# A change to a kernel

A Trainium2 kernel in raw Bass. Each change is traced through the code before it is run; then its result is given, and at the end why.

## The inputs

From the reference program:

~~~python
kernel_name = 'mk_macaron_d1_jaxref_r8_aeec90'
_drawn_inputs = setup_inputs
def setup_inputs(seed: int=0):
    np.random.seed(seed)
    _w = jnp.asarray
    def _L0_attn_setup():
        import jax, jax.numpy as jnp
        import numpy as np
        B, L, D, P = (4, 512, 128, 32)
        EPS = 1e-08
        def _feature_map(x):
            return jax.nn.elu(x) + 1.0
        key = jax.random.key(seed)
        kx, kq, kk, kv, kp = jax.random.split(key, 5)
        x = jax.random.normal(kx, (B, L, D), dtype=jnp.float32)
        scale = 1.0 / np.sqrt(D)
        Wq = jax.random.uniform(kq, (D, D), jnp.float32, -scale, scale)
        Wk = jax.random.uniform(kk, (D, D), jnp.float32, -scale, scale)
        Wv = jax.random.uniform(kv, (D, D), jnp.float32, -scale, scale)
        g = jax.random.normal(kp, (D, P), dtype=jnp.float32)
        proj, _ = jnp.linalg.qr(g, mode='reduced')
        return {'x': x, 'Wq': Wq, 'Wk': Wk, 'Wv': Wv, 'proj': proj}
    _L0_attn_in = _L0_attn_setup()
    def _L0_ffn_setup():
        import jax, jax.numpy as jnp
        import numpy as np
        D_MODEL = 128
        D_FF = 512
        N_EXPERTS = 4
        key = jax.random.key(seed)
        ks = jax.random.split(key, 8)
        s_in = 1.0 / np.sqrt(D_MODEL)
        s_ff = 1.0 / np.sqrt(D_FF)
        x = jax.random.normal(ks[0], (4, 256, D_MODEL), dtype=jnp.float32)
        W1 = jax.random.uniform(ks[1], (N_EXPERTS, D_MODEL, D_FF), jnp.float32, -s_in, s_in)
        b1 = jax.random.uniform(ks[2], (N_EXPERTS, D_FF), jnp.float32, -s_in, s_in)
        W2 = jax.random.uniform(ks[3], (N_EXPERTS, D_FF, D_MODEL), jnp.float32, -s_ff, s_ff)
        b2 = jax.random.uniform(ks[4], (N_EXPERTS, D_MODEL), jnp.float32, -s_ff, s_ff)
        Wg = jax.random.uniform(ks[5], (D_MODEL, N_EXPERTS), jnp.float32, -s_in, s_in)
        bg = jax.random.uniform(ks[6], (N_EXPERTS,), jnp.float32, -s_in, s_in)
        return {'x': x, 'W1': W1, 'b1': b1, 'W2': W2, 'b2': b2, 'Wg': Wg, 'bg': bg}
    _L0_ffn_in = _L0_ffn_setup()
    _d = {'L0_attn_x': _L0_attn_in['x'], 'L0_attn_Wq': _L0_attn_in['Wq'], 'L0_attn_Wk': _L0_attn_in['Wk'], 'L0_attn_Wv': _L0_attn_in['Wv'], 'L0_attn_proj': _L0_attn_in['proj'], 'L0_ffn_W1': _L0_ffn_in['W1'], 'L0_ffn_b1': _L0_ffn_in['b1'], 'L0_ffn_W2': _L0_ffn_in['W2'], 'L0_ffn_b2': _L0_ffn_in['b2'], 'L0_ffn_Wg': _L0_ffn_in['Wg'], 'L0_ffn_bg': _L0_ffn_in['bg']}
    _x0 = _d['L0_attn_x']
    _d['L0_attn_x'] = jax.random.normal(jax.random.fold_in(jax.random.key(seed), 1), (2, 2048, 128), dtype=_x0.dtype)
    del _x0
    return _d
def setup_inputs(seed=0):
    import zlib
    import numpy as np
    out = dict(_drawn_inputs(seed))
    spreads = {}
    factors = {}
    for name, (base, spread) in spreads.items():
        noise = np.random.default_rng([zlib.crc32(name.encode()), seed]).standard_normal(out[name].shape)
        drawn = base * np.exp(spread * noise) if base else spread * noise
        out[name] = jnp.asarray(drawn.astype(out[name].dtype))
    for name, factor in factors.items():
        out[name] = (out[name] * factor).astype(out[name].dtype)
    return out
~~~

## The kernel

This version passes the check below. Parts that the changes do not touch are left out, as marked.

~~~python
import concourse.bass as bass
from concourse import mybir
from contextlib import ExitStack
import itertools
class Stage:
    def __init__(self, sem):
        self.sem = sem
    def done(self, instruction):
        instruction.then_inc(self.sem, 1)
def need(eng, stage, j):
    if j >= 0:
        eng.wait_ge(stage.sem, j + 1)
class Chain:
    def __init__(self, eng, sem):
        self.eng, self.sem, self.n = eng, sem, 0
    def did(self, instruction, wait=True):
# ... lines 17 to 20 left out
def build(nc, x, wq, wk, wv, proj, w1, b1, w2, b2, wg, bg, out):
    f32, bf16, i32 = mybir.dt.float32, mybir.dt.bfloat16, mybir.dt.int32
    ALU, ACT, AX = mybir.AluOpType, mybir.ActivationFunctionType, mybir.AxisListType
    P = 128
    B, L, D = x.shape
    NE, _, F = w1.shape
    R = proj.shape[1]
    NC = F // P
    T = L // P
    V = T + NE - 1
    GS = 4
    NG = T // GS
    SW = F + NC + D
    WG = 96
# ... lines 35 to 37 left out
    BANK = 512
# ... lines 39 to 41 left out
    assert D == P and B == 2 and T % GS == 0 and GS * R == P and NE * T <= 256
# ... lines 43 to 48 left out
    with ExitStack() as ctx:
        def sb(name, shape, dt=f32):
            return ctx.enter_context(nc.sbuf_tensor(name, shape, dt))
        def several(name, shape, n, dt=f32):
            return [sb(f"{name}{i}", shape, dt) for i in range(n)]
        def sem(name):
            return ctx.enter_context(nc.semaphore(name))
# ... lines 56 to 66 left out
        Pr = sb("Pr", [P, R])
# ... lines 68 to 77 left out
        lane_b = sb("lane_b", [P, P], bf16)
# ... lines 79 to 85 left out
        blocks = sb("blocks", [P, GS])
        same = sb("same", [P, P])
# ... lines 88 to 99 left out
        ST1 = several("ST1_", [P, T, 6], B)
        MV1 = several("MV1_", [P, T, 2], B)
        VE1 = several("VE1_", [P, T], B)
        RS1 = several("RS1_", [P, T], B)
        VE2 = several("VE2_", [P, T], B)
        xTs = several("xTs", [P, GS * P], 2)
        KQ = several("KQ", [P, 2, T * R], B)
# ... lines 107 to 113 stand in the diff
        QT = sb("QT", [P, NG * P])
        DEN = sb("DEN", [P, T])
        DENE = sb("DENE", [P, T])
        Z = sb("Z", [P, T])
        lgm, lg, eq, pref, wh, wh3 = (sb(n, [P, NE, T]) for n in ("lgm", "lg", "eq", "pref", "wh", "wh3"))
        top, first, pos = (sb(n, [P, T]) for n in ("top", "first", "pos"))
        hot = sb("hot", [P, NE, T], bf16)
        cum = sb("cum", [P, NE * T])
        pos_i, tile_i, slot_i = (sb(n, [P, T], i32) for n in ("pos_i", "tile_i", "slot_i"))
        nslot, one = sb("nslot", [P, T]), sb("one", [P, 1])
# ... lines 124 to 126 left out
        SL = sb("SL", [P, T, P], bf16)
# ... lines 128 to 139 left out
        S1, S2 = several_psum(ctx, nc, "S", 2, BANK, f32)
# ... lines 141 to 152 left out
        rt = stages("rt", "lgn lgm a1 hot cnt cb neg sl away sla inv tab visit src")
        ffn = stages("ffn", "norm xT xTs up hT down res out")
        sd = stages("sd", "xT xTs mm")
        la = stages("la", "ve rstd kq exp kr z part parts gt gts kv kvs qT qTs")
# ... lines 157 to 159 left out
            return 2 * f + b
        def g_rows(f, b):
            return (G0, G1)[f][b]
        def row(f, b, t, lo=0, n=D):
            return g_rows(f, b)[:, t * RW + lo:t * RW + lo + n]
        def cols(b, lo, n, c):
            return G0[b][:, :].rearrange("p (t c) -> p t c", c=RW)[:, lo:lo + n, c]
# ... lines 167 to 173 stand in the diff
        def group(ph, j):
            return ph * len(GROUPS) + j
        def group_of_tile(k):
            ph, t = divmod(k, T)
            return group(ph, max(j for j, (first, _) in enumerate(GROUPS) if first <= t))
        def norms_of(ph, v):
            def at(p):
                return NORM_EARLY if p in (1, 2) else NORM_LATE
            return ([(ph, t) for t in range(T) if at(ph)[t] == v and (ph, v) != (0, 0)] +
                    [(ph + 1, t) for t in range(T) if ph + 1 < 2 * B and at(ph + 1)[t] + V == v])
        def tau(ph, t):
            return ph * T + t
        def full(s):
            return V <= s < 3 * V and 4 <= s % V < 12
        def need_res(eng, s):
            need(eng, ffn["res"], sum(not full(i) for i in range(s + 1)) - 1)
        def hots_of(r):
            return NG - 1
        def far_hots(r, g):
            return sum(NG - hots_of(i) for i in range(r)) + g - hots_of(r)
        def need_hots(eng, r, g):
            if g < hots_of(r):
                need(eng, rt["sl"], sum(hots_of(i) for i in range(r)) + g)
            else:
                need(eng, rt["sla"], far_hots(r, g))
        def chunk_ahead(s, lead):
            ph, v = divmod(s + lead, V)
            return (ph, v) if ph < 2 * B and v % CHUNK == 0 else None
        def loaded(eng, table, ph, lo, unit):
            f, b = divmod(ph, 2)
            _, values = nc.values_load_multi_w_load_instructions(
                table[f][b][0:1, lo:lo + CHUNK], engines=[eng.engine], min_val=0, max_val=(NE - 1) * unit,
                skip_runtime_bounds_check_because="DVE keeps experts within 0..NE-1 and tiles within 0..T-1")
# ... lines 207 to 220 stand in the diff
            H = T // 2
            w1_v = W1[:, :].rearrange("p (e k) -> p e k", e=NE)
            w2_v = W2[:, :].rearrange("p (c e d) -> p e c d", e=NE, d=D)
            def load_x(b, i):
                n = T // XN[b]
                eng.dma_start(X0[b][:, i * n:(i + 1) * n, :], x_b[b][:, i * n:(i + 1) * n, :]).then_inc(s_x[b][i], 16)
            def load_w2(e):
# ... lines 228 to 240 left out
            eng.dma_start(w1_v[:, :, F + NC:SW], b2.unsqueeze(0).to_broadcast([P, NE, D])).then_inc(s_w["b2"], 16)
# ... lines 242 to 254 left out
            def copy_slab(s):
                ph, v = divmod(s, V)
                if v % CHUNK == (s == 1):
                    need(eng, rt["visit"], ph)
                    v -= v % CHUNK
                    offs.update({ph * V + v + i: e for i, e in enumerate(loaded(eng, v_slab, ph, v, SW))})
# ... lines 261 to 272 left out
            for s in range(2 * B * V):
                ph, v = divmod(s, V)
                if s + SLAB_LEAD < 2 * B * V:
# ... lines 276 to 283 left out
        def _(eng):
# ... lines 285 to 289 left out
            eng.memset(blocks[:, :], 1.0).then_inc(s_const, 1)
# ... lines 291 to 296 left out
            eng.affine_select(out=blocks[:, :], in_=blocks[:, :], compare_op=ALU.is_ge, fill=0.0, base=0,
                              pattern=[[-R, GS]], channel_multiplier=1).then_inc(s_const, 1)
# ... lines 299 to 303 left out
            eng.affine_select(out=blocks[:, :], in_=blocks[:, :], compare_op=ALU.is_ge, fill=0.0, base=R - 1,
                              pattern=[[R, GS]], channel_multiplier=-1).then_inc(s_const, 1)
# ... lines 306 to 309 left out
            for i in range(GS):
                eng.wait_ge(s_same, i + 1)
                eng.affine_select(out=same[:, :].rearrange("p (c r) -> p c r", r=R),
                                  in_=same[:, :].rearrange("p (c r) -> p c r", r=R), compare_op=ALU.not_equal, fill=1.0,
                                  base=-i * R, pattern=[[0, GS], [-1, R]], channel_multiplier=1).then_inc(s_same, 1)
# ... lines 315 to 318 left out
            def pow_la(b, g):
                lo, hi = g * GS, (g + 1) * GS
                need(eng, la["ve"], b * NG + g)
                la["rstd"].done(eng.tensor_tensor(RS1[b][:, lo:hi], VE1[b][:, lo:hi], neghalf[:, lo:hi], ALU.pow))
            def pow_lb(b, g):
                lo, hi = g * GS, (g + 1) * GS
                need(eng, lb["ve"], b * NG + g)
                lb["rstd"].done(eng.tensor_tensor(cols(b, lo, GS, D + 1), VE2[b][:, lo:hi], neghalf[:, lo:hi], ALU.pow))
            issued = Stage(s_issued)
            count = itertools.count()
            def rested(columns):
                k = next(count)
                need(eng, issued, k - 1)
                if k:
                    eng.memset(rest[:, 0:columns], 0.0)
            def gather(f, b, t, second=False, columns=4 * P):
                if second:
                    next(count)
                else:
                    rested(columns)
                if t == 0:
                    need(eng, rt["src"], ph_of(f, b))
                    if f == 0:
                        eng.wait_ge(s_rows0[b], 64)
                    else:
                        eng.wait_ge(s_rows1[b], 16 * NG)
                eng.indirect_dma_start(out=row(f, b, t, 0, RW), out_offset=None, in_=(rows0, rows1)[f][b],
                                       in_offset=bass.IndirectOffsetOnAxis(ap=src[f][b][:, t:t + 1], axis=0),
                                       engine_sem=issued.sem)\
                   .then_inc(s_gather[b][t], 16)
            def scatter(b, t, second=False, columns=4 * P):
                if second:
                    next(count)
                else:
                    rested(columns)
                need(eng, ffn["out"], ph_of(1, b) * V + t + NE - 1)
                index = G1[b][:, t * RW + D + 2:t * RW + D + 3].bitcast(i32)
                eng.indirect_dma_start(out=out_rows, out_offset=bass.IndirectOffsetOnAxis(ap=index, axis=0),
                                       in_=row(1, b, t), in_offset=None, engine_sem=issued.sem).then_inc(s_scatter, 16)
            def begun(s):
                need(eng, ffn["out"], s - 1)
            def midway(s):
                need(eng, ffn["up"], min(s + UP_LEAD, 2 * B * V - 1))
            def attention_pow(ph, v):
# ... lines 363 to 370 stand in the diff
                need(eng, rt["a1"], r)
                need(eng, rt["inv"], r - 1)
                eng.tensor_tensor(AV[:, :, 1, :], A1[:, :, :], lane_f[:, 0:T].unsqueeze(2).to_broadcast([P, T, T]), ALU.mult)\
                   .then_inc(s_av, 1)
            def gather_first(f, b, s, k):
                gather(f, b, 3 * k // 2)
                if k % 2:
# ... lines 378 to 386 stand in the diff
            for t in range(EARLY0):
                gather(0, 0, t)
            for v in range(V):
                s = v
                begun(s)
                if v in (1, 2):
                    pow_front(1, v - 1)
                if v + EARLY0 < T:
                    gather(0, 0, v + EARLY0, second=v in (1, 2))
                if v == HOT0 + 2:
                    place_tiles(1)
                if v >= FIRST0:
                    gather(0, 1, v - FIRST0)
# ... lines 400 to 419 stand in the diff
                attention_pow(2, v)
                for t in SCATTERS.get(v, ()):
                    scatter(0, t)
                if v == HOT1 + 1:
                    place_tiles(3)
# ... lines 425 to 437 stand in the diff
            chain = Chain(eng, s_dve)
            did = chain.did
            eng.wait_ge(s_const, 17)
            eng.memset(ones_b[:, :], 1.0).then_inc(s_constd, 1)
            eng.memset(zeros[:, :], 0.0).then_inc(s_constd, 1)
            eng.memset(Wkq[:, 2 * R + NE:WG], 0.0).then_inc(s_constd, 1)
            eng.tensor_copy(below_b[:, :], below[:, :]).then_inc(s_constd, 1)
            eng.tensor_copy(lane_b[:, :], lane_i[:, :]).then_inc(s_constd, 1)
# ... lines 446 to 456 left out
            def front_variance(b, h):
                lo, hi = h * T // 2, (h + 1) * T // 2
                S = ST0[b]
                did(eng.tensor_tensor(rb_[:, lo:hi], S[:, lo:hi, 1], S[:, lo:hi, 4], ALU.subtract), False)
                did(eng.tensor_tensor(rc[:, lo:hi], S[:, lo:hi, 2], S[:, lo:hi, 5], ALU.add), False)
                did(eng.tensor_tensor(ra[:, lo:hi], S[:, lo:hi, 1], S[:, lo:hi, 4], ALU.add))
                did(eng.tensor_tensor(rd[:, lo:hi], rb_[:, lo:hi], rb_[:, lo:hi], ALU.mult), False)
                did(eng.tensor_scalar(MR0[b][:, lo:hi, 0], ra[:, lo:hi], 0.5, None, ALU.mult), False)
                did(eng.tensor_scalar(re[:, lo:hi], rc[:, lo:hi], 1.0 / D, EPS_LN, ALU.mult, ALU.add))
                ln0["ve"].done(eng.scalar_tensor_tensor(out=VE0[b][:, lo:hi], in0=rd[:, lo:hi], scalar=0.25,
                                                        in1=re[:, lo:hi], op0=ALU.mult, op1=ALU.add))
            def split_b2(step):
# ... lines 469 to 475 left out
                if step == 3:
                    did(eng.tensor_tensor(B2l[:, :], B2f[:, :], B2m[:, :], ALU.subtract), False)
                    did(eng.tensor_scalar(B2h[:, :], B2h[:, :], ident[0:3, 0:1], None, ALU.mult))
                if step == 4:
                    did(eng.scalar_tensor_tensor(out=B2m[:, :], in0=B2m[:, :], scalar=ident[0:3, 1:2], in1=B2h[:, :],
                                                 op0=ALU.mult, op1=ALU.add))
                if step == 5:
                    eng.scalar_tensor_tensor(out=B2s[0:3, :], in0=B2l[:, :], scalar=ident[0:3, 2:3], in1=B2m[:, :],
                                             op0=ALU.mult, op1=ALU.add).then_inc(s_foldd, 1)
# ... lines 485 to 487 left out
            def center_qkv():
                eng.wait_ge(s_w["w3"], 48)
                did(eng.tensor_reduce(W3m[:, :], W3[:, :, :], AX.X, ALU.add))
                eng.scalar_tensor_tensor(out=W3[:, :, :], in0=W3m[:, :].unsqueeze(2).to_broadcast([P, 3, D]),
                                         scalar=-1.0 / D, in1=W3[:, :, :], op0=ALU.mult, op1=ALU.add)\
                   .then_inc(s_foldd, 1)
            def folded():
                eng.wait_ge(s_fold, 2)
                eng.tensor_copy(Wkq[:, 0:2 * R], TR[:, 0:2 * R]).then_inc(s_foldd, 1)
# ... lines 497 to 499 left out
                eng.tensor_copy(Wkq[:, 2 * R:2 * R + NE], Wg[:, 0:NE]).then_inc(s_foldd, 1)
            def te(a):
                return a[:, :, :].rearrange("p e t -> p t e")
            def over_e(a):
                return a[:, :].unsqueeze(1).to_broadcast([P, NE, T])
            def route_hot(f, b):
                ph = ph_of(f, b)
                if f == 0:
                    need(eng, fr["mm"], b * NG + NG - 1)
                    need(eng, ln0["rstd"], 2 * b + 1)
                    logits, rstd = S1[:, 0:NE * T].rearrange("p (t e) -> p e t", e=NE), MR0[b][:, :, 1]
                else:
                    need(eng, lb["num"], b * NG + NG - 1)
                    rt["lgn"].done(eng.tensor_tensor(lgn[:, :, :], S2[:, 256:256 + NE * T].rearrange("p (t e) -> p e t", e=NE),
                                                     LGX[b][:, :, :].rearrange("p t e -> p e t"), ALU.add))
# ... lines 515 to 517 left out
                rt["lgm"].done(eng.tensor_tensor(lgm[:, :, :], logits, rstd.unsqueeze(1).to_broadcast([P, NE, T]), ALU.mult))
                need(eng, rt["lgm"], ph)
                did(eng.tensor_tensor(lg[:, :, :], lgm[:, :, :], Bg[:, :].unsqueeze(2).to_broadcast([P, NE, T]), ALU.add))
                did(eng.tensor_reduce(top[:, :], te(lg), AX.X, ALU.max))
                did(eng.tensor_tensor(eq[:, :, :], lg[:, :, :], over_e(top), ALU.is_ge))
                did(eng.scalar_tensor_tensor(out=pref[:, :, :], in0=eq[:, :, :], scalar=-8.0, in1=exp_no[:, :, :],
                                             op0=ALU.mult, op1=ALU.add))
                did(eng.tensor_reduce(first[:, :], te(pref), AX.X, ALU.min))
                rt["hot"].done(eng.tensor_tensor(hot[:, :, :], pref[:, :, :], over_e(first), ALU.is_equal))
            def route_slots(f, b):
                ph = ph_of(f, b)
                need(eng, rt["cnt"], ph)
                did(eng.tensor_tensor_scan(cum[:, :], S2[:, 0:NE * T], zeros[:, :], 0.0, ALU.add, ALU.add))
                c3 = cum[:, :].rearrange("p (e t) -> p e t", e=NE)
                rt["cb"].done(eng.tensor_tensor(wh[:, :, :], c3, S2[:, 256:256 + NE * T].rearrange("p (e t) -> p e t", e=NE),
                                                ALU.add))
                need(eng, rt["cb"], ph)
                did(eng.tensor_tensor(wh3[:, :, :], wh[:, :, :], hot[:, :, :], ALU.mult), False)
                did(eng.tensor_copy(end_i[:, :], c3[:, 0:NE - 1, T - 1]))
                did(eng.tensor_reduce(pos[:, :], te(wh3), AX.X, ALU.add), False)
                did(eng.tensor_scalar(flo_i[:, :], end_i[:, :], 7, None, ALU.arith_shift_right))
                did(eng.tensor_copy(pos_i[:, :], pos[:, :]))
                did(eng.tensor_scalar(tile_i[:, :], pos_i[:, :], 7, None, ALU.arith_shift_right), False)
                did(eng.tensor_scalar(slot_i[:, :], pos_i[:, :], P - 1, None, ALU.bitwise_and))
                rt["neg"].done(eng.tensor_scalar(nslot[:, :], slot_i[:, :], -1.0, None, ALU.mult))
                eng.wait_ge(s_av, 2 * ph)
# ... lines 544 to 553 stand in the diff
                                             op1=ALU.add))
                over_v = [P, NE - 1, VW]
                did(eng.tensor_tensor(ge[:, :, :], lane_f[:, :].unsqueeze(1).to_broadcast(over_v),
                                      vis[:, :].unsqueeze(2).to_broadcast(over_v), ALU.is_ge))
                did(eng.tensor_reduce(exf[:, :], ge[:, :, :].rearrange("p e v -> p v e"), AX.X, ALU.add))
                did(eng.scalar_tensor_tensor(out=qv[:, :], in0=exf[:, :], scalar=-float(P), in1=q0[:, :], op0=ALU.mult,
                                             op1=ALU.add), False)
                for table, unit in ((v_slab, SW), (v_exp, D)):
                    did(eng.tensor_scalar(table[f][b][:, :], exf[:, :], float(unit), None, ALU.mult), False)
                rt["visit"].done(eng.tensor_scalar(v_row[f][b][:, :], exf[:, :], float(RW), None, ALU.mult))
            def visit_masks(f, b):
# ... lines 565 to 567 left out
                did(eng.tensor_tensor(ge2[:, :, :], qv[:, :].unsqueeze(1).to_broadcast(over_v),
                                      ends.unsqueeze(2).to_broadcast(over_v), ALU.is_ge))
                did(eng.tensor_reduce(own[:, :], ge2[:, :, :].rearrange("p e v -> p v e"), AX.X, ALU.add))
                did(eng.tensor_tensor(own[:, :], own[:, :], exf[:, :], ALU.is_equal))
                did(eng.tensor_scalar(mask[f][b][:, :], own[:, :], 0.5, None, ALU.mult))
            def route_src(f, b):
                ph = ph_of(f, b)
                need(eng, rt["inv"], ph)
                rt["tab"].done(eng.tensor_copy(tab[:, :, :], S2[:, 0:2 * T].rearrange("p (c t) -> p c t", t=T)))
                need(eng, rt["tab"], ph)
                did(eng.scalar_tensor_tensor(out=tok[:, :], in0=tab[:, 0, :], scalar=float(T), in1=tab[:, 1, :],
                                             op0=ALU.mult, op1=ALU.add))
                rt["src"].done(eng.tensor_scalar(src[f][b][:, :], tok[:, :], -float(T), None, ALU.add))
            at = {}
            def load_rows(ph, v):
                f, b = divmod(ph, 2)
                at.update({ph * V + v + i: (v + i) * RW - e for i, e in enumerate(loaded(eng, v_row, ph, v, RW))})
            def norm(ph, t):
# ... lines 586 to 590 left out
                ffn["norm"].done(eng.tensor_scalar(xn[k % NXN][:, :], row(f, b, t), row(f, b, t, D, 1), row(f, b, t, D + 1, 1),
                                                   ALU.subtract, ALU.mult))
            def residual(s):
                ph, v = divmod(s, V)
# ... lines 595 to 600 left out
                r = g_rows(f, b)[:, bass.ds(at[s], D)]
                ffn["res"].done(eng.scalar_tensor_tensor(out=r, in0=slab[s % NSLAB][:, F + NC:SW],
                                                         scalar=mask[f][b][:, v:v + 1], in1=r, op0=ALU.mult, op1=ALU.add))
            def finish(s):
                ph, v = divmod(s, V)
                f, b = divmod(ph, 2)
                need(eng, ffn["down"], s)
                if s + RES_LEAD <= 2 * B * V and not full(s + RES_LEAD - 1):
# ... lines 609 to 611 left out
                r = g_rows(f, b)[:, bass.ds(at[s], D)]
                ffn["out"].done(eng.scalar_tensor_tensor(out=r, in0=DN[s % 2][:, 0:D], scalar=mask[f][b][:, v:v + 1],
                                                         in1=r, op0=ALU.mult, op1=ALU.add))
            def la_stat(b, t):
                need(eng, ffn["out"], b * V + t + NE - 1)
                did(eng.bn_stats(ST1[b][:, t, :], row(0, b, t)), False)
            def la_variance(b, g):
# ... lines 619 to 622 left out
                la["ve"].done(eng.tensor_scalar(VE1[b][:, lo:hi], MV1[b][:, lo:hi, 1], EPS_LN, None, ALU.add))
            def la_scaled(b, g):
                lo = g * GS * R
                need(eng, sd["mm"], b * NG + g)
                need(eng, la["rstd"], b * NG + g)
                S = S1[:, 0:GS * WG].rearrange("p (t k) -> p t k", k=WG)
                o = KQ[b][:, :, lo:lo + GS * R].rearrange("p c (t r) -> p t c r", r=R)
                rs = RS1[b][:, g * GS:(g + 1) * GS].unsqueeze(2).unsqueeze(3).to_broadcast([P, GS, 2, R])
                did(eng.tensor_copy(LGX[b][:, g * GS:(g + 1) * GS, :], S[:, :, 2 * R:2 * R + NE]), False)
                did(eng.tensor_tensor(o, S[:, :, 0:2 * R].rearrange("p t (c r) -> p t c r", r=R), rs, ALU.mult))
                la["kq"].done(eng.tensor_scalar(KM[b][:, :, lo:lo + GS * R], KQ[b][:, :, lo:lo + GS * R], 0.0, None, ALU.min))
            def la_features(b, g_lo, g_hi):
                for g in range(g_lo, g_hi):
                    lo, hi = g * GS * R, (g + 1) * GS * R
                    need(eng, la["exp"], b * NG + g)
                    did(eng.scalar_tensor_tensor(out=KQ[b][:, :, lo:hi], in0=KQ[b][:, :, lo:hi], scalar=0.0,
                                                 in1=KM[b][:, :, lo:hi], op0=ALU.max, op1=ALU.add))
                    if g == 0:
                        need(eng, la["part"], b - 1)
                    la["kr"].done(eng.tensor_tensor(KR[:, lo:hi].rearrange("p (t r) -> p t r", r=R),
                                                    KQ[b][:, 0, lo:hi].rearrange("p (t r) -> p t r", r=R),
                                                    RS1[b][:, g * GS:(g + 1) * GS].unsqueeze(2).to_broadcast([P, GS, R]),
                                                    ALU.mult))
            def la_z(b, g_lo, g_hi):
                lo, hi = g_lo * GS, g_hi * GS
                q = KQ[b][:, 1, lo * R:hi * R].rearrange("p (t r) -> p t r", r=R)
                did(eng.tensor_reduce(DEN[:, lo:hi], q, AX.X, ALU.add))
                did(eng.tensor_scalar(DENE[:, lo:hi], DEN[:, lo:hi], EPS_Z, None, ALU.add))
                did(eng.reciprocal(Z[:, lo:hi], DENE[:, lo:hi]))
                la["z"].done(eng.tensor_tensor(q, q, Z[:, lo:hi].unsqueeze(2).to_broadcast([P, hi - lo, R]), ALU.mult))
            def la_gt(b):
                need(eng, la["gt"], b)
                need(eng, la["kv"], b - 1)
                la["gts"].done(eng.tensor_copy(GT[:, :], S2[:, 0:P]))
            def la_kv(b):
                need(eng, la["kv"], b)
                need(eng, lb["num"], b * NG - 1)
# ... lines 660 to 667 stand in the diff
                r = G0[b][:, :].rearrange("p (t c) -> p t c", c=RW)[:, lo:hi, 0:D]
                lb["x2"].done(eng.tensor_tensor(r, S1[:, :].rearrange("p (t d) -> p t d", d=D), r, ALU.add))
                need(eng, lb["x2"], b * NG + g)
                for t in range(lo, hi):
                    did(eng.bn_stats(ST1[b][:, t, :], row(0, b, t)), t == hi - 1)
                for t in range(lo, hi):
                    did(eng.bn_aggr(row(0, b, t, D, 2), ST1[b][:, t, :]), t == hi - 1)
                lb["ve"].done(eng.tensor_scalar(VE2[b][:, lo:hi], cols(b, lo, GS, D + 1), EPS_LN, None, ALU.add))
# ... lines 676 to 691 left out
            route_src(0, 0)
# ... lines 693 to 706 left out
            for s in range(2 * B * V):
                ph, v = divmod(s, V)
                f, b = divmod(ph, 2)
                finish(s)
                if ph in (1, 2):
                    o = ph - 1
                    if v == 1:
                        la_scaled(o, NG - 1)
                    if v == 2:
                        la_features(o, NG - 1, NG)
# ... lines 717 to 729 stand in the diff
                for ahead in norms_of(ph, v):
                    norm(*ahead)
                if s + RES_LEAD < 2 * B * V and not full(s + RES_LEAD):
                    residual(s + RES_LEAD)
                if (ahead := chunk_ahead(s, RES_LEAD + 1)):
                    load_rows(*ahead)
                if ph == 0 and 11 <= v < 17:
                    split_b2(v - 11)
                if f == 0:
                    for t in stats_of(ph, v):
                        la_stat(b, t)
                    for g in range(NG - 1):
                        if v == VAR_AT[ph][g]:
                            la_variance(b, g)
                        if v == SCALED_AT[ph][g]:
                            la_scaled(b, g)
                if f == 0 and v == 18:
                    la_variance(b, NG - 1)
                if ph in (1, 2):
                    if v == 0:
# ... lines 750 to 764 stand in the diff
        @block.tensor
        def _(eng):
            def busy(n):
                for _ in range(n):
                    eng.matmul(DN[0][:, 0:P], mean_w[:, :], mean_w[:, :], start=True, stop=True)
            def front_turn(k):
                b, g = divmod(k, NG)
# ... lines 772 to 776 left out
            def front_gate(k):
# ... lines 778 to 780 left out
                for i in range(GS):
                    c = (g * GS + i) * NE
                    n = eng.matmul(S1[:, c:c + WG], xTs[k % 2][:, i * P:(i + 1) * P], Wg[:, :], start=True, stop=True)
                fr["mm"].done(n)
            def fold():
# ... lines 786 to 788 left out
                eng.matmul(TR[:, 0:R], W3[:, 0, :], Pr[:, :], start=True, stop=True)
                eng.matmul(TR[:, R:2 * R], W3[:, 1, :], Pr[:, :], start=True, stop=True)
# ... lines 791 to 793 left out
            def counts(ph):
                need(eng, rt["hot"], ph)
                h = hot[:, :, :].rearrange("p e t -> p (e t)")
                eng.matmul(S2[:, 0:NE * T], ones_b[:, :], h, start=True, stop=True)
                rt["cnt"].done(eng.matmul(S2[:, 256:256 + NE * T], below_b[:, :], h, start=True, stop=True))
            def inverse(ph, c_lo, c_hi):
                if c_lo == 0:
                    need(eng, rt["cb"], ph)
                    eng.wait_ge(s_av, 2 * ph + 2)
                for t in range(c_lo * GS, c_hi * GS):
                    if t % GS == 0:
                        need_hots(eng, ph, t // GS)
                    i = eng.matmul(S2[:, 0:2 * T], SL[:, t, :], AV[:, t, :, :].rearrange("p c t -> p (c t)"),
                                   start=(t == 0), stop=(t == T - 1))
                if c_hi == NG:
                    rt["inv"].done(i)
            expert_at = {}
            def load_visits(ph, v):
                need(eng, rt["visit"], ph)
                expert_at.update({ph * V + v + i: e for i, e in enumerate(loaded(eng, v_exp, ph, v, D))})
# ... lines 814 to 821 left out
            def up(s):
                ph, v = divmod(s, V)
# ... lines 824 to 840 left out
            def side_turn(b, g):
                k = b * NG + g
                need(eng, ffn["out"], b * V + g * GS + GS - 1 + NE - 1)
# ... lines 844 to 847 left out
                else:
                    need(eng, la["kq"], k - 1)
                for i in range(GS):
                    n = eng.transpose(S1[:, i * P:(i + 1) * P], row(0, b, g * GS + i), ident[:, :])
                sd["xT"].done(n)
            def side_kq(b, g):
                k = b * NG + g
                need(eng, sd["xTs"], k)
                for i in range(GS):
                    n = eng.matmul(S1[:, i * WG:(i + 1) * WG], xTs[k % 2][:, i * P:(i + 1) * P], Wkq[:, :], start=True,
                                   stop=True)
                sd["mm"].done(n)
            def la_sum(b, g_lo, g_hi):
                if g_lo == 0:
                    need(eng, rt["tab"], b + 1)
                for t in range(g_lo * GS, g_hi * GS):
                    if t % GS == 0:
                        need(eng, la["kr"], b * NG + t // GS)
                    c = t % GS * R
                    i = eng.matmul(S2[c:c + R, 0:P], KR[:, t * R:(t + 1) * R], row(0, b, t), start=(t < GS), stop=(t >= T - GS))
                if g_hi == NG:
                    la["part"].done(i)
            def la_fold(b):
                need(eng, la["parts"], b)
                eng.wait_ge(s_same, GS + 1)
                la["gt"].done(eng.matmul(S2[:, 0:P], PT[:, :], same[:, :], start=True, stop=True))
            def la_q(b):
                need(eng, la["z"], 2 * b + 1)
                for g in range(NG):
                    i = eng.transpose(S1[:, g * P:(g + 1) * P], KQ[b][:, 1, g * P:(g + 1) * P], ident[:, :])
                la["qT"].done(i)
            def la_kv(b):
                need(eng, la["gts"], b)
                la["kv"].done(eng.matmul(S2[:, P:P + D + NE], GT[:, :], WvT[:, :], start=True, stop=True))
            def lb_num(b, g):
                need(eng, la["kvs"], b)
# ... lines 884 to 890 stand in the diff
            busy(7)
            eng.wait_ge(s_const, 17)
            eng.wait_ge(s_w["wg"], 16)
            eng.matmul(TR[:, 0:NE], mean_w[:, :], Wg[:, 0:NE], start=True, stop=True).then_inc(s_fold, 1)
            front_turn(0)
            busy(5)
            front_turn(1)
# ... lines 898 to 907 left out
            counts(0)
# ... lines 909 to 913 left out
            inverse(0, 0, NG)
# ... lines 915 to 927 left out
            for s in range(2 * B * V):
                ph, v = divmod(s, V)
# ... lines 930 to 932 left out
                hot_at = HOT0 if ph == 0 else HOT1
                if ph in (1, 2):
                    o = ph - 1
                    if v == 0:
                        side_turn(o, NG - 1)
                    if v == 1:
                        side_kq(o, NG - 1)
# ... lines 940 to 950 stand in the diff
                if (ahead := chunk_ahead(s, UP_LEAD + 1)):
                    load_visits(*ahead)
                if ph < B and v in TURNS:
                    side_turn(ph, TURNS.index(v))
                if ph < B and v - 1 in TURNS:
                    side_kq(ph, TURNS.index(v - 1))
                if ph in (1, 2):
                    if v == 1:
                        la_sum(o, 0, 2)
                    if v == 2:
# ... lines 961 to 968 stand in the diff
            eng.dma_start(Bg[:, :], bg.unsqueeze(0).to_broadcast([P, NE])).then_inc(s_w["bg"], 16)
            for i, w in enumerate((wk, wq, wv)):
                eng.dma_start(W3[:, i, :], w).then_inc(s_w["w3"], 16)
            eng.dma_start(Pr[:, :], proj).then_inc(s_w["pr"], 16)
            eng.dma_start(B2f[:, :], b2.rearrange("e d -> (e d)").unsqueeze(0).to_broadcast([3, NE * D])).then_inc(s_w["b2f"], 16)
            eng.dma_start(B1r[:, :], b1.rearrange("e (c p) -> (e c) p", p=P)).then_inc(s_w["b1"], 16)
            eng.wait_ge(s_const, 7)
# ... lines 976 to 991 left out
            def side_copy(k):
# ... lines 993 to 996 left out
                sd["xTs"].done(eng.activation(xTs[k % 2][:, :], S1[:, :], ACT.Copy))
# ... lines 998 to 1001 left out
            def hots(r, g):
                need(eng, rt["neg"], r)
# ... lines 1004 to 1006 left out
                for i in range(GS):
                    n = eng.activation(away[:, i, :], lane_b[:, :], ACT.Abs, bias=nslot[:, g * GS + i:g * GS + i + 1])
                rt["away"].done(n)
                need(eng, rt["away"], k)
                rt["sla"].done(eng.activation(SL[:, g * GS:(g + 1) * GS, :], away[:, :, :], ACT.Relu, bias=one[:, :], scale=-1.0))
            def la_exp(b, g_lo, g_hi):
                for g in range(g_lo, g_hi):
                    lo, hi = g * GS * R, (g + 1) * GS * R
                    need(eng, la["kq"], b * NG + g)
                    la["exp"].done(eng.activation(KM[b][:, :, lo:hi], KM[b][:, :, lo:hi], ACT.Exp))
            def la_part(b):
                need(eng, la["part"], b)
                need(eng, la["gt"], b - 1)
                la["parts"].done(eng.activation(PT[:, :], S2[:, 0:P], ACT.Copy))
            def la_q(b):
                need(eng, la["qT"], b)
                need(eng, lb["num"], b * NG - 1)
                la["qTs"].done(eng.activation(QT[:, :], S1[:, :], ACT.Copy))
# ... lines 1025 to 1039 left out
            for s in range(2 * B * V):
                ph, v = divmod(s, V)
# ... lines 1042 to 1056 left out
                if s + UP_LEAD < 2 * B * V and not (late and v < 2):
# ... lines 1058 to 1060 left out
                hot_at = HOT0 if ph == 0 else HOT1
                if ph < B + 1 and v == hot_at + 2:
                    place_lanes(ph + 1)
                    for g in range(hots_of(ph + 1), NG):
# ... lines 1065 to 1067 left out
def several_psum(ctx, nc, name, n, width, dt):
    return [ctx.enter_context(nc.psum_tensor(f"{name}{i}", [128, width], dt)) for i in range(n)]
# ... lines 1070 to 1087 left out
~~~

## The check

Each version is built for the chip and then run in the instruction-level simulator with its race detector on. The run must end, and the outputs must be finite and agree with the reference within bounds. A version can fail by a data race, a semaphore race, a deadlock, NaN or inf, wrong values, a read of memory that it has not written, or a refusal by the build. The simulator fills memory that was never written with NaN and refuses most reads of bytes that still belong to an earlier tile.

## Change 1, to the kernel above

~~~diff
--- before.py
+++ after.py
@@ -107,7 +107,7 @@
         KM = several("KM", [P, 2, T * R], B)
         KR = sb("KR", [P, T * R])
         GT, PT = sb("GT", [P, P]), sb("PT", [P, P])
-        KV = sb("KV", [P, GS, D])
+        KV = sb("KV", [P, D])
         KVg = sb("KVg", [P, GS, NE])
         LGX = several("LGX", [P, T, NE], B)
         lgn = sb("lgn", [P, NE, T])
@@ -167,7 +167,7 @@
         GROUPS = ((0, 1), (1, 1), (2, 1), (3, 1), (4, 1), (5, 1), (6, 2), (8, 2), (10, 2), (12, 2), (14, 2))
         GROUP_AT = (-4, -3, -2, -1, 0, 1, 2, 4, 6, 8, 10)
         NORM_LATE = (-5, -4, -3, -2, -1, 0, 1, 1, 2, 3, 4, 5, 6, 7, 8, 9)
-        NORM_EARLY = (-5, -4, -3, -2, -1, 0, 0, 1, 1, 2, 2, 3, 4, 5, 7, 9)
+        NORM_EARLY = (-5, -4, -3, -2, -1, 0, 0, 1, 1, 2, 2, 3, 4, 5, 6, 6)
         def groups_of(ph, v):
             return ([(ph, j) for j, at in enumerate(GROUP_AT) if at == v] +
                     [(ph + 1, j) for j, at in enumerate(GROUP_AT) if at + V == v and ph + 1 < 2 * B])
@@ -207,14 +207,14 @@
             return [e.with_bounds(min_val=max(0, v - T + 1) * unit, max_val=min(NE - 1, v) * unit)
                     for v, e in zip(range(lo, V), values)]
         UP_LEAD, RES_LEAD, SLAB_LEAD = 3, 2, 5
-        HOT0, HOT1 = 4, 8
+        HOT0, HOT1 = 4, 7
         FIRST0, FIRST1 = HOT0 + 4, HOT1 + 4
         TURNS = (9, 12, 15)
-        VAR_AT = ((7, 11, 15), (7, 12, 15))
+        VAR_AT = ((7, 11, 15), (10, 12, 15))
         SCALED_AT = ((10, 13, 16), (11, 14, 16))
         def stats_of(ph, v):
-            if ph == 1 and 8 <= v <= 12:
-                return range(GS, 2 * GS + 1) if v == 12 else ()
+            if ph == 1 and 8 <= v <= 13:
+                return {10: range(4, 7), 11: (7,), 13: (8, 9)}.get(v, ())
             return range(v - NE, T) if v == V - 1 else (v - NE,) if v >= NE else ()
         @block.sync
         def _(eng):
@@ -363,8 +363,12 @@
                 o = ph - 1
                 if ph < B and v == V - 1:
                     pow_la(ph, NG - 1)
-                if ph > 0 and 4 <= v < 4 + NG:
-                    pow_lb(o, v - 4)
+                if ph > 0 and v == 4:
+                    pow_lb(o, 0)
+                if ph == 2 and v == 4:
+                    scatter(0, 0)
+                if ph > 0 and 4 <= v < 3 + NG:
+                    pow_lb(o, v - 3)
                 if ph < B and v in VAR_AT[ph]:
                     pow_la(ph, VAR_AT[ph].index(v))
             def place_tiles(r):
@@ -378,9 +382,8 @@
                     midway(s)
                     gather(f, b, 3 * k // 2 + 1)
             EARLY0, NEXT0, NEXT1 = 8, V - FIRST0, 3 * (V - FIRST1) // 2
-            SCATTERS = {v: (v - 4,) for v in range(4, 12)}
-            DONE0, PAIRS1 = 8, 10
-            LAST1 = 2 * (V - FIRST1)
+            SCATTERS = {5: (1,), 6: (2,), 7: (3,), 8: (4,), 9: (5,), 10: (6,)}
+            DONE0, PAIRS1 = 7, 10
             pow_front(0, 0)
             pow_front(0, 1)
             place_tiles(0)
@@ -400,20 +403,20 @@
                 attention_pow(0, v)
             for v in range(V):
                 s = V + v
-                if v != FIRST1:
+                if v not in (FIRST1, FIRST1 + 1):
                     attention_pow(1, v)
                 begun(s)
                 if v + NEXT0 < T:
                     gather(0, 1, v + NEXT0)
-                if v == HOT1 + 2:
+                if v == HOT1 + 1:
                     place_tiles(2)
                 if v >= FIRST1:
                     gather_first(1, 0, s, v - FIRST1)
-                if v == FIRST1:
+                if v in (FIRST1, FIRST1 + 1):
                     attention_pow(1, v)
             for v in range(V):
                 s = 2 * V + v
-                if v <= FIRST1:
+                if v < FIRST1:
                     begun(s)
                 if v + NEXT1 < T:
                     gather(1, 0, v + NEXT1)
@@ -425,13 +428,8 @@
                 if v >= FIRST1:
                     gather(1, 1, 2 * (v - FIRST1), columns=2 * P)
                     gather(1, 1, 2 * (v - FIRST1) + 1, columns=2 * P)
-            gather(1, 1, LAST1, columns=2 * P)
-            gather(1, 1, LAST1 + 1, columns=2 * P)
-            for t in range(DONE0, T, 2):
-                scatter(0, t, columns=2 * P)
-                scatter(0, t + 1, second=True)
-            for t in range(T):
-                scatter(1, t, second=(t % 2 == 1 or t > PAIRS1), columns=2 * P)
+            for k, (b, t) in enumerate([(0, t) for t in range(DONE0, T)] + [(1, t) for t in range(T)]):
+                scatter(b, t, second=(k % 2 == 1 or (b, t) > (1, PAIRS1)), columns=2 * P)
             eng.wait_ge(s_scatter, 16 * B * T)
         @block.vector
         def _(eng):
@@ -544,10 +542,11 @@
                 rt["a1"].done(eng.tensor_tensor(A1[:, :, :], tile_i[:, :].unsqueeze(2).to_broadcast([P, T, T]),
                                                 lane_f[:, 0:T].unsqueeze(1).to_broadcast([P, T, T]), ALU.is_equal))
             def route_hots(r):
-                for c in range(0, hots_of(r) * GS, GS):
-                    rt["sl"].done(eng.tensor_tensor(SL[:, c:c + GS, :],
-                                                    slot_i[:, c:c + GS].unsqueeze(2).to_broadcast([P, GS, P]),
-                                                    lane_b[:, :].unsqueeze(1).to_broadcast([P, GS, P]), ALU.is_equal))
+                need(eng, rt["neg"], r)
+                for t in range(hots_of(r) * GS):
+                    n = eng.tensor_scalar(SL[:, t, :], lane_b[:, :], nslot[:, t:t + 1], 0.0, ALU.add, ALU.is_equal)
+                    if t % GS == GS - 1:
+                        rt["sl"].done(n)
             def visit_tables(f, b):
                 e_no = exp_no[:, 1:NE, 0]
                 did(eng.scalar_tensor_tensor(out=vis[:, :], in0=flo_i[:, :], scalar=float(T - 1), in1=e_no, op0=ALU.min,
@@ -660,8 +659,7 @@
                 S = S2[:, P:P + D + NE]
                 did(eng.tensor_tensor(KVg[:, :, :], S[:, D:D + NE].unsqueeze(1).to_broadcast([P, GS, NE]),
                                       blocks[:, :].unsqueeze(2).to_broadcast([P, GS, NE]), ALU.mult))
-                la["kvs"].done(eng.tensor_tensor(KV[:, :, :], S[:, 0:D].unsqueeze(1).to_broadcast([P, GS, D]),
-                                                 blocks[:, :].unsqueeze(2).to_broadcast([P, GS, D]), ALU.mult))
+                la["kvs"].done(eng.tensor_copy(KV[:, :], S[:, 0:D]))
             def lb_x2(b, g):
                 lo, hi = g * GS, (g + 1) * GS
                 need(eng, lb["num"], b * NG + g)
@@ -717,13 +715,17 @@
                         la_z(o, NG - 1, NG)
                     if v == 3:
                         la_gt(o)
-                    if 4 <= v < 4 + NG:
-                        lb_x2(o, v - 4)
+                        la_kv(o)
+                    if v == 4:
+                        lb_x2(o, 0)
+                        lb_x2(o, 1)
+                    if v in (5, 6):
+                        lb_x2(o, v - 3)
                 r = (0, 1) if ph == 0 else (1, ph - 1)
                 hot_at = HOT0 if ph == 0 else HOT1
                 if ph < B + 1 and v == hot_at + 2:
                     route_hots(ph + 1)
-                if ph < B and v == hot_at + 4:
+                if ph < B + 1 and v == hot_at + 4:
                     route_src(*r)
                 if ph == 0 and v == 0:
                     norm(0, 5)
@@ -750,15 +752,11 @@
                         la_features(o, 0, NG - 1)
                     if v == 1:
                         la_z(o, 0, NG - 1)
-                    if v == 3:
-                        la_kv(o)
                 if ph < B + 1:
                     if v == hot_at:
                         route_hot(*r)
                     if v == hot_at + 1:
                         route_slots(*r)
-                    if ph == 2 and v == hot_at + 3:
-                        route_src(*r)
                     if v == hot_at + 5:
                         visit_tables(*r)
                         visit_masks(*r)
@@ -884,7 +882,9 @@
                 need(eng, la["qTs"], b)
                 need(eng, lb["x2"], b * NG + g - 1 if g else -1)
                 q = QT[:, g * P:(g + 1) * P]
-                eng.matmul(S1[:, :], q, KV[:, :, :].rearrange("p t d -> p (t d)"), start=True, stop=True)
+                for i in range(GS):
+                    at = slice(i * R, (i + 1) * R)
+                    eng.matmul(S1[:, i * D:(i + 1) * D], q[at, :], KV[at, :], start=True, stop=True)
                 lb["num"].done(eng.matmul(S2[:, 256 + g * GS * NE:256 + (g + 1) * GS * NE], q,
                                           KVg[:, :, :].rearrange("p t e -> p (t e)"), start=True, stop=True))
             eng.wait_ge(s_mean, 1)
@@ -940,11 +940,11 @@
                     if v == 3:
                         la_q(o)
                         la_fold(o)
-                    if 4 <= v < 4 + NG:
-                        lb_num(o, v - 4)
-                if ph < B + 1 and v == hot_at + 2:
+                    if v in (4, 5, 6):
+                        lb_num(o, (0, 2, 3)[v - 4])
+                if ph == 0 and v == hot_at + 2:
                     counts(ph + 1)
-                if ph < B and v == hot_at + 4:
+                if ph == 0 and v == hot_at + 4:
                     inverse(ph + 1, 2, 4)
                 if s + UP_LEAD < 2 * B * V:
                     up(s + UP_LEAD)
@@ -961,8 +961,14 @@
                         la_sum(o, 2, 4)
                     if v == 3:
                         la_kv(o)
-                if ph < B + 1 and v == hot_at + 3:
-                    inverse(ph + 1, 0, 4 if ph == 2 else 2)
+                    if v == 4:
+                        lb_num(o, 1)
+                    if v == hot_at + 2:
+                        counts(ph + 1)
+                    if v == hot_at + 4:
+                        inverse(ph + 1, 0, NG)
+                if ph == 0 and v == hot_at + 3:
+                    inverse(ph + 1, 0, 2)
         @block.scalar
         def _(eng):
             eng.dma_start(Wg[:, 0:NE], wg).then_inc(s_w["wg"], 16)
~~~

### Trace

1. The hunks in order:
- `KV` shrinks to `[P, D]`.
- `NORM_EARLY` moves tiles 14 and 15 to v=6.
- `HOT1` is 7, so `FIRST1` is 11; `VAR_AT[1]` and `stats_of` for phase 1 change.
- `attention_pow` spreads `pow_lb` over v=4..6 and holds scatter(0,0) in phase 2.
- `SCATTERS`, `DONE0` and the tail loops are rewritten, and `LAST1` goes.
- In phase 1, `place_tiles(2)` sits at v=8, and `attention_pow(1, 12)` follows the gather.
- `route_hots` uses `tensor_scalar` on `nslot`.
- Vector `la_kv` copies `KV`, and moves to v=3 early.
- Two `lb_x2` run at v=4; `route_src` is unified.
- `lb_num` becomes four K=32 matmuls into `S1`.
- Tensor `counts` moves to the end of a step for phases 1 and 2, where the whole `inverse` now also stands.

2. Gather coverage. V=19. `NEXT1` = 3*8//2 = 12. With k=0..7, `3*k//2` gives 0,1,3,4,6,7,9,10, and odd k adds 2,5,8,11: tiles 0..11. The next phase gives 12..15 at v=0..3. Phase 3's `2*(v-11)` and its successor at v=11..18 give 0..15, so no `LAST1` tail is owed.

3. Scatter coverage. Tile 0 is in `attention_pow(2, 4)`, 1..6 come from the table, 7..15 from the tail, then 16 of batch 1: 32 in all, equal to `16 * B * T` on `s_scatter`. Either branch draws exactly one count per call, so `need(eng, issued, k - 1)` asks for exactly the number issued. Each scatter keeps `need(eng, ffn["out"], ...)`; tile 0 asks for phase 2 visit 3, finished before vector v=4.

4. Statistics in phase 1. v=4..7 give tiles 0..3; v=10 gives 4..6; v=11 gives 7; v=13 gives 8,9; v=14..17 give 10..13; v=18 gives 14,15. Variance 0 at v=10 has 0..3, variance 1 at v=12 has 4..7, variance 2 at v=15 has 8..11. Tile 6 at v=10 asks for output 9, already finished. `pow_la(1,0)` runs on GpSimd at v=10 and `la_scaled(1,0)` at vector v=11 waits for it. `pow_la(1,1)` runs after the v=12 gathers and is needed at v=14. No cycle.

5. `route_hots`: `lane_b + nslot == 0` is true exactly where lane equals slot, and values to 127 are exact in bf16. `nslot` is an f32 `[P,1]` scalar beside an immediate, a legal DVE form. Could it be read stale? `need(eng, rt["neg"], r)` follows its write. `sl` rises at t=3,7,11, three per round, which is what `need_hots` counts. Earlier tiles of a group finish first on the strict FIFO. The previous inverse was awaited by `route_src`, so overwriting `SL` is ordered.

6. `la_kv` on vector at v=3 early waits for tensor's `la_kv` at the end of v=3. Tensor needs `gts`, issued by `la_gt(o)` just before, and the step's `up` for visit 6, whose tile 6 was normalized at v=0. Closed. The copy of `S[:, 0:D]` writes all 128 rows, and `kvs` is waited before `lb_num`. `KVg` precedes it on the same engine.

7. The pair of `lb_x2` at v=4: tensor issues num 0 early, then `up` of visit 7, then num 1 late. Num 1 asks x2 for group 0, which vector signals before waiting for num 1. The `up` needs tile 7, normalized at v=1; the turn at v=4 needs 8 and 9, normalized at v=1 and 2. Num 2 at v=5 waits for x2 of group 1; num 3 at v=6 waits for group 2. GpSimd takes pow 0, then in phase 2 scatter 0, then pow 1, none waiting on later vector work.

8. Routing in phases 1 and 2. Vector v=7 `route_hot` needs num 3 (tensor v=6) and the last `pow_lb` (GpSimd v=6). Vector v=8 waits for `cnt`, which tensor issues at the end of v=9. Tensor must pass v=9: `side_turn(1,0)` asks for output 6, `up(12)` needs tiles normalized at v=4 and 5. Scalar's `up` work at v=9 stands before its `hots`, which wait on `neg`. The body of `down` is left out; a wait for output 7 or 8 would already be satisfied. `place_tiles(2)` on GpSimd v=8 waits for `a1` from that same vector block, and nothing in the block needs later GpSimd work.

9. `route_src` early at v=11 waits for `inverse` at the end of tensor v=11. Tensor's `up(14)` needs tile 14, turned at v=10 after its norm at v=6. The inverse waits for `cb`, `s_av` and the hots of v=8 and 9. Vector has finished visit 11 before waiting. GpSimd's first gather then waits for `src`. Visit tables at v=12 precede the loads for the next phase. Closed.

10. Early norms. At vector v=6, tile 15 is normalized while turns reach tile 11; the former peak gap was three, now four. `NXN` and the wait are left out, so this remains a possible stall without printed proof. Data are present: phase 1 issues gather 15 at v=4, phase 2 at v=3.

11. `lb_num`: `q[at, :]` has rows 32i..32i+31 by 128 columns, and `KV[at, :]` the same rows by 128. Output columns i*128..i*128+127 match the old masked product, since zero blocks contributed nothing. Both operands start at 0, 32, 64, 96, which the TensorE page allows. Each matmul has `start=True`, clearing bits of the whole bank, yet none accumulates later, so finished data stay.

12. Does a bank conflict arise there? All four are different row tiles writing one 2 KiB bank of `S1`, all quadrants, without a wait between them. The Trainium skill's PSUM page says such writes from different row tiles may collide on silicon, whereas its TensorE page says matmuls start and end in program order. Their byte ranges are disjoint, and they are on one engine. An overlap check between engines has nothing to report, a row-tile check would. This is a true hardware hazard that the printed code does not close.

13. Weighing: counts, arithmetic and waits all close. The riskiest new access is the four-row-tile write to `S1`; in a simulator it is held by TensorE's program order and by `lb["num"]` on the following matmul before vector reads. The hidden `NXN` is second. The forecast is a pass, with a PSUM bank conflict report as the main alternative.

Verdict before the run: it passes the check (chance of passing: 62 in 100).

### Result

The version failed with a data race.

~~~text
PsumBankConflict: PSUM bank conflict (core 0): PE WRITE(S0) and the earlier PE WRITE(S0) both use PSUM bank 6, partitions 0-31, and nothing orders them: the earlier instruction is PE instruction #417 and engine PE is only synchronized with PE instructions through #409. PSUM collision: two Tensor Engine matmuls from different row tiles (stationary operands at SBUF partitions 0 and 32, tiling mode 32x128) write the same PSUM bank quadrant (partitions 0-127 and 0-127) without ordering. The PE array runs different row tiles of one tiling mode concurrently; on trn2 this is NRT error 1004 (PSUM_COLLISION) at 4 or more fp32 columns per matmul and silently wrong sums at 1-2 columns.
Prior Instruction I-4971 :  PE Matmult wait:S[s_la_qTs]>=1 out=[dt.float32@S0_set:[[512, 128], [1, 128]]] in=[dt.float32@KV_set:[[128, 32], [1, 128]], dt.float32@QT_set:[[512, 32], [1, 128]]] start_tensor_calc=True stop_tensor_calc=True tile_size=(32, 128) tile_position=(0, 0) 
Current Instruction I-4972 :  PE Matmult out=[dt.float32@S0_set+128:[[512, 128], [1, 128]]] in=[dt.float32@KV_set+4096:[[128, 32], [1, 128]], dt.float32@QT_set+16384:[[512, 32], [1, 128]]] start_tensor_calc=True stop_tensor_calc=True tile_size=(32, 128) tile_position=(32, 0) 
~~~

## Trying a fix

Step 12 of the trace found it. PE I-4971 and I-4972 are iterations i=0 and i=1 of the new `lb_num` loop, row tiles 0 and 32, both writing S0, bank 6. Queue order is insufficient; with all four writing this one bank, a wait or an explicit drain must separate consecutive row tiles.

~~~diff
--- before.py
+++ after.py
@@ -154,5 +154,5 @@
         ffn = stages("ffn", "norm xT xTs up hT down res out")
         sd = stages("sd", "xT xTs mm")
-        la = stages("la", "ve rstd kq exp kr z part parts gt gts kv kvs qT qTs")
+        la = stages("la", "ve rstd kq exp kr z part parts gt gts kv kvs qT qTs row")
         lb = stages("lb", "num x2 ve rstd")
         block = ctx.enter_context(nc.Block(no_gpsimd_drain=True))
@@ -885,5 +885,6 @@
                 for i in range(GS):
                     at = slice(i * R, (i + 1) * R)
-                    eng.matmul(S1[:, i * D:(i + 1) * D], q[at, :], KV[at, :], start=True, stop=True)
+                    need(eng, la["row"], (b * NG + g) * GS + i - 1)
+                    la["row"].done(eng.matmul(S1[:, i * D:(i + 1) * D], q[at, :], KV[at, :], start=True, stop=True))
                 lb["num"].done(eng.matmul(S2[:, 256 + g * GS * NE:256 + (g + 1) * GS * NE], q,
                                           KVg[:, :, :].rearrange("p t e -> p (t e)"), start=True, stop=True))
~~~

Each row-tile matmul raises `la["row"]` on completion, and the next waits for exactly that count. The calls run in order of b and g, so the index runs 0 to 31 without a gap, and no wait depends on another engine. The compact `KV` stays. One semaphore is added, whose total is not printed. The larger risk is a later fault in the moved routing or the early norms, which the first stop could have hidden. Chance of passing: 77 in 100.

The patched version passed the check.

The run confirms that the waits on `la["row"]` remove the conflict and that nothing later fails the check; the patched version was not run on a chip. The patch cures the fault and keeps the compact `KV`. It gives up the overlap of the four row tiles. At i = 0 the new wait adds no needed order: for later groups of a batch `lb["x2"]` already follows the previous group's matmuls, and for the first group of batch 1 `la["qTs"]` does, since scalar `la_q` waits for the last `lb["num"]` of batch 0.

## Why change 1 failed

The deciding rule is in the message and in the Trainium skill's PSUM page: matmuls from different row tiles of one tiling mode may not write one bank and quadrant at the same time, and software must order them. Disjoint columns do not help. Before the change, one K = 128 matmul wrote all of `S1`, a single row tile, so no second writer could run beside it.

A chip would be harmed too: the PSUM page records error 1004 at 4 or more fp32 columns per matmul, and these have 128.

The trace in hindsight. Step 12 found the pair and the rule, and even wrote "a row-tile check would". Step 13 then dismissed it: "in a simulator it is held by TensorE's program order". That matmuls start and end in program order does not keep them apart; the TensorE page shows different row tiles starting about 4 ns apart and overlapping. `at = slice(i * R, (i + 1) * R)` with R = 32 and the shared `S1` settled the case before the run. Step 11 took the start partitions 0, 32, 64, 96 as merely allowed, although they are what makes four row tiles.

Other corrections: step 10's "former peak gap was three, now four" is wrong by its own measure. The old `NORM_EARLY` already normalizes tile 13 at v=5, where `GROUP_AT` has turns only through tile 9, so the gap was already four. Step 9's "hots of v=8 and 9" is also off: `route_hots` on vector and the `hots` loop on scalar both run at `hot_at + 2`, which is v=9. Neither slip bears on the failure. Step 13's "counts, arithmetic and waits all close" is false too, since no wait stood between the four row tiles. It also credits `lb["num"]`, which orders the vector's read after the matmuls but nothing among the four.

To carry over. When a full-K matmul is split into partition slices of its operands, note each slice's start partition and its output bank: slices in different row tiles of one tiling mode that write one PSUM bank and quadrant need a wait or an explicit drain between them, even on one engine and with disjoint columns.
